# A change to a kernel

A Trainium2 kernel in raw Bass. Each change is traced through the code before it is run; then its result is given, and at the end why.

## The inputs

From the reference program:

~~~python
kernel_name = 'mk_cond_resid_d2_seqx_r2_710a6b'
~~~

The reference program's inputs, by name, type and shape:

~~~text
x: float32 [8, 512, 512]
cond_1024: float32 [8, 512]
mask_Bx1x1xS_ff0: float32 [8, 1, 1, 512]
L0_cond_c_attn_w: float32 [512, 1536]
L0_cond_c_attn_b: float32 [1536]
L0_cond_c_proj_w: float32 [512, 512]
L0_cond_c_proj_b: float32 [512]
L0_cond_uk_w: float32 [512, 512]
L0_cond_uk_b: float32 [512]
L0_cond_uv_w: float32 [512, 512]
L0_cond_uv_b: float32 [512]
L1_cond_Wx: float32 [512, 512]
L1_cond_Wh: float32 [512, 512]
L1_cond_b: float32 [512]
~~~

## The kernel

This version passes the check below. Parts that the changes do not touch are left out, as marked.

~~~python
from contextlib import ExitStack
import concourse.bass as bass
from concourse import mybir
P = 128
Q = 32
B = 8
S = 512
D = 512
H = 16
DH = D // H
C = D // P
HC = H // C
BLOCKS = S // P
PAIRS = B // 2
TRIPS = BLOCKS * PAIRS
UNITS = 2 * H
HEADS = TRIPS * UNITS
GROUPS = HEADS // HC
STEPS = S // (BLOCKS * PAIRS)
HALF = STEPS // 2
OUTS = S // HALF
SCALE = DH ** -0.5
ROOT = DH ** 0.5
BANK = 512
PROBS = 4
TURNED = 6
TILES = 2
VTILES = 3
TURN_LAG = 4
PV_LAG = 10
F32 = mybir.dt.float32
F32R = mybir.dt.float32r
ALU = mybir.AluOpType
ACT = mybir.ActivationFunctionType
AX = mybir.AxisListType
WEIGHT_LOADS = 16 * 2
SETUP_LOADS = 16 * 11
LAGS = {
    "DVE": {"xsplit": 0.7, "q": 0.7, "k": 0.7, "v": 0.2, "imgscore": 0.2, "score": 0.2, "turn": 0.2, "imgprob": 0.0,
            "total": 0.5, "norm": 0.2, "attnlow": 0.9, "proj": 0.2, "step": 0.1, "out": 0.2},
    "ACT": {"xsplit": 0.0, "q": 0.2, "k": 0.2, "score": 0.8, "turn": 0.2, "imgprob": 0.2, "imgturn": 0.2,
            "rowturn": 0.2, "norm": 0.6, "wx": 0.2, "x1n": 0.2, "step": 0.7},
    "POOL": {"mskload": 0.0, "keep": 0.2, "vstore": 1.0, "x1n": 0.8, "finished": 0.0, "out": 1.0},
    "SP": {"xload": 0.8, "vimgload": 0.5, "q": 1.3, "k": 1.3, "kqload": 0.0, "vload": 0.5},
}
DENSE_KINDS = ("q", "k", "v", "imgscore", "imgturn", "rowturn", "proj", "wx", "x1n", "out")
def block_of(g):
    return g // PAIRS
def main_order():
    out = []
    def project(g):
        return ([("xsplit", g, k, 0.0) for k in range(2)]
                + [e for c in (0, 1) for e in (("q", g, c, 1.4), ("k", g, c, 1.4), ("imgscore", g, c, 0.5))]
                + [("v", g, i, 1.4) for i in range(4)] + [("vstore", g, 0, 0.0)]
                + [e for c in (2, 3) for e in (("q", g, c, 1.4), ("k", g, c, 1.4), ("imgscore", g, c, 0.5))])
    def finish(g):
        last = "keep" if block_of(g) == BLOCKS - 1 else "wx"
        return ([("proj", g, c, 1.4) for c in range(C)] + [("xload", g + 2, 0, 0.0)] * (g + 2 < TRIPS)
                + [("x1n", g, e, 0.85) for e in range(2)]
                + [(last, g, c, 1.7 * (last == "wx")) for c in range(C)] + [("finished", g, 0, 0.0)])
    out += [("xload", 0, 0, 0.0), ("xload", 1, 0, 0.0), ("mskload", 0, 0, 0.0), ("mskload", 0, 1, 0.0),
            ("vimgload", 0, 0, 0.0), ("vimgload", 0, 1, 0.0)] + project(0)
    side, loads = [], [("kqload", group, 0, 0.0) for group in range(TILES)]
    loads += [("vload", group, 0, 0.0) for group in range(VTILES)]
    def flush():
        ready = {(kind, g, i) for kind, g, i, _ in out[-200:]}
        for load in list(loads):
            trip, c = load[1] // 8, load[1] % C
            after = ("k", trip, c) if load[0] == "kqload" else ("vstore", trip, 0)
            if after in ready or load[1] % 8 > C:
                out.append(load)
                loads.remove(load)
    for u in range(HEADS + 2 * H):
        g, h = divmod(u, UNITS)
        if h == 0 and g < TRIPS:
            out += side
            flush()
            side = project(g + 1) if g + 1 < TRIPS else []
        if h == 10 and g:
            side = finish(g - 1) + side
        block, h2 = divmod(u, H)
        if h2 == 8 and 0 < block <= 2 * TRIPS:
            out.append(("norm", block - 1, 0, 0.9))
            if block + 1 < 2 * TRIPS:
                out.append(("vimgload", (block + 1) // 2, (block + 1) % 2, 0.0))
        if h2 == 9 and 0 < block <= 2 * TRIPS:
            out.append(("attnlow", block - 1, 0, 0.0))
        p = block_of(min(g, TRIPS - 1))
        if u >= PV_LAG and (u - PV_LAG) % HC == 0 and u - PV_LAG < HEADS:
            v = u - PV_LAG
            out.append(("pv", v // HC, 0, 0.05 + 0.213 * (block_of(v // UNITS) + 1)))
            if v // HC + VTILES < GROUPS:
                loads.append(("vload", v // HC + VTILES, 0, 0.0))
        if TURN_LAG <= u < HEADS + TURN_LAG:
            v = u - TURN_LAG
            out.append(("turn", v, 0, 0.11 * (block_of(v // UNITS) + 1)))
        if u < HEADS:
            out.append(("score", u, 0, max(0.11, 0.053 * (p + 1)) + 0.06))
            if u % HC == HC - 1 and u // HC + TILES < GROUPS:
                loads.append(("kqload", u // HC + TILES, 0, 0.0))
            if h2 == 15 and block + 2 < 2 * TRIPS:
                out.append(("mskload", (block + 2) // 2, block % 2, 0.0))
        if 0 < block <= 2 * TRIPS:
            out += {1: [("imgprob", block - 1, 0, 0.0)], 2: [("total", block - 1, 0, 0.0)],
                    4: [("imgturn", block - 1, 0, 0.15)], 5: [("rowturn", block - 1, 0, 0.45)]}.get(h2, [])
        if g < TRIPS:
            room = UNITS - 1 - h
            take = len(side) if room == 0 else -(-len(side) // (room + 1))
            if h < 10 and g:
                take = 0
            out += side[:take]
            side = side[take:]
        else:
            out += side
            side = []
        flush()
    return out
def order():
    main = main_order()
    ends = {g: n for n, (kind, g, _, _) in enumerate(main) if kind == "finished"}
    begins = {}
    for n, (kind, g, _, _) in enumerate(main):
        if kind in ("wx", "keep"):
            begins.setdefault(g, n)
    place = {}
    for group in range((BLOCKS - 1) * PAIRS):
        first, last = ends[group + PAIRS - 1] + 1, begins[group + PAIRS]
        whole = sum(w for *_, w in main[first:last])
        done, n = 0.0, 0
        for at in range(first, last):
            done += main[at][3]
            while n < STEPS and done >= whole * (n + 0.5) / STEPS:
                place.setdefault(at, []).append(group * STEPS + n)
                n += 1
        assert n == STEPS
    plan = {name: [] for name in ("PE", "DVE", "ACT", "POOL", "SP")}
    clock = 0.0
    def put(kind, g, i, w):
        nonlocal clock
        plan["PE"].append((len(plan["PE"]), kind, g, i))
        clock += w
        for name, lags in LAGS.items():
            if kind in lags:
                plan[name].append((clock + lags[kind], kind, g, i))
    def step(t):
        put("step", t, 0, 0.85)
        if t % HALF == 1 and t > HALF:
            put("out", t // HALF - 1, 0, 0.5)
    for at, (kind, g, i, w) in enumerate(main):
        put(kind, g, i, w)
        for t in place.get(at, []):
            step(t)
    put("tail", 0, 0, 4.0)
    for t in range((BLOCKS - 1) * P, S):
        step(t)
        clock += 1.2
    put("out", OUTS - 1, 0, 0.5)
    return {name: [event[1:] for event in sorted(plan[name], key=lambda event: event[0])] for name in plan}
def attention_recurrence(nc, x, cond, mask, w_qkv, b_qk, b_v, w_proj, b_proj, uk_w, uk_b, uv_w, uv_b,
                         w_x, w_h, b_h, ident_in, causal_in, headmask_in, out):
    ORDER = order()
    JOB = {}
    for kind, g, i in ORDER["PE"]:
        if kind in DENSE_KINDS:
            JOB[kind, g, i] = len(JOB)
    with ExitStack() as ctx:
        def sb(name, shape, dt=F32):
            return ctx.enter_context(nc.sbuf_tensor(name, shape, dt))
        def sem(name):
            return ctx.enter_context(nc.semaphore(name))
# ... lines 171 to 173 left out
        wproj_lo = sb("wproj_lo", [P, C, D], F32R)
        wx = sb("wx", [P, C, D])
        wh = sb("wh", [P, C, D])
        bqk = sb("bqk", [P, 2, C])
# ... lines 178 to 203 left out
        total = sb("total", [P, 2, H])
# ... lines 205 to 215 left out
        dense = [ctx.enter_context(nc.psum_tensor(f"dense{i}", [P, BANK], F32)) for i in range(2)]
        scores = [ctx.enter_context(nc.psum_tensor(f"scores{i}", [P, BANK], F32)) for i in range(2)]
        turned = [ctx.enter_context(nc.psum_tensor(f"turned{i}", [P, BANK], F32)) for i in range(2)]
        pv = ctx.enter_context(nc.psum_tensor("pv", [P, BANK], F32))
        rec = ctx.enter_context(nc.psum_tensor("rec", [P, BANK], F32))
        vnew = vbuf[:, 0:2 * D].rearrange("p (e d) -> p e d", e=2)
# ... lines 222 to 244 left out
        kq_dram = nc.dram_tensor("kq_dram", [3, PAIRS, P, C, 2, P + S], F32, kind="Internal").ap()
        v_dram = nc.dram_tensor("v_dram", [B, S, D], F32, kind="Internal").ap()
        vimg_dram = nc.dram_tensor("vimg_dram", [B, H, D], F32, kind="Internal").ap()
        x1_dram = nc.dram_tensor("x1_dram", [B, S, D], F32, kind="Internal").ap()
# ... lines 249 to 263 left out
        vimg_loaded = [sem(f"vimg_loaded{e}") for e in range(2)]
        vimg_stored = sem("vimg_stored")
        mask_scaled = sem("mask_scaled")
        mask_ready = sem("mask_ready")
        q_high = sem("q_high")
        k_high = sem("k_high")
        q_stored = [sem(f"q_stored{i}") for i in range(2)]
        k_stored = [sem(f"k_stored{i}") for i in range(2)]
        tile_loaded = [sem(f"tile_loaded{i}") for i in range(TILES)]
        v_stored = sem("v_stored")
        v_loaded = [sem(f"v_loaded{i}") for i in range(VTILES)]
        dense_ready = sem("dense_ready")
        dense_copied = [sem(f"dense_copied{i}") for i in range(2)]
        scores_ready = sem("scores_ready")
        shifted_ready = sem("shifted_ready")
        probs_ready = sem("probs_ready")
        turned_ready = sem("turned_ready")
        turned_copied = [sem(f"turned_copied{i}") for i in range(2)]
        pv_done = sem("pv_done")
# ... lines 283 to 302 left out
        def folded(ap):
            return ap.rearrange("p (j f c) -> p f j c", j=C, f=C)
        def bank(kind, g, i):
            return dense[JOB[kind, g, i] % 2]
        def copied(kind, g, i):
            return dense_copied[JOB[kind, g, i] % 2]
        def wait_bank(eng, kind, g, i):
            n = JOB[kind, g, i]
            if n > 1:
                eng.wait_ge(dense_copied[n % 2], n // 2)
        def wait_dense(eng, kind, g, i):
            eng.wait_ge(dense_ready, JOB[kind, g, i] + 1)
        def wait_copied(eng, kind, g, i):
            n = JOB[kind, g, i]
            eng.wait_ge(dense_copied[n % 2], n // 2 + 1)
        def heads_tile(group):
            n = P + P * (block_of(group // 8) + 1)
            return kq_tiles[:, group % TILES, 0:HC * n].rearrange("p (j n) -> p j n", j=HC)
        def rec_bank(t):
            return scores[0] if t >= (BLOCKS - 1) * P and t % 2 == 0 else rec
        def split_product(out, hi, lo, moving_hi, moving_lo, first, last):
            pe = nc.tensor
            pe.matmul(out, hi, moving_hi, start=first, stop=False)
            pe.matmul(out, hi, moving_lo, start=False, stop=False)
            return pe.matmul(out, lo, moving_hi, start=False, stop=last)
        def halves(e):
            return [(slice(None), slice(C // 2 * k, C // 2 * (k + 1)), slice(P * e, P * e + P)) for k in range(2)]
        block = ctx.enter_context(nc.Block())
        @block.sync
        def _(sp):
            for tile, a in ((ident[:], ident_in), (cond_sb, cond), (ukb[:], uk_b), (headmask, headmask_in),
                            (bv[:], uv_b.rearrange("(a n) -> a n", a=1).broadcast_to([P, D])),
                            (bqk[:], b_qk), (bproj[:], b_proj), (bx[:], b_h), (causal[:], causal_in),
                            (uk_raw, uk_w), (uv_raw, uv_w)):
                sp.dma_start(tile, a).then_inc(setup_loaded, 16)
            for i in range(2 * C):
                f, half = divmod(i, 2)
                sp.dma_start(raw_qkv[i], w_qkv[:, f, W2 * half:W2 * (half + 1)]).then_inc(qkv_loaded[i], 16)
            sp.wait_ge(setup_turned, 2 * C)
            for c in range(C):
                sp.dma_start(raw_proj[c], w_proj[:, c, :]).then_inc(proj_loaded, 16)
            for kind, g, i in ORDER["SP"]:
                p, r = divmod(g, PAIRS)
                if kind == "xload":
                    if g > 1:
                        wait_copied(sp, "proj", g - 2, C - 2)
                        wait_copied(sp, "proj", g - 2, C - 1)
                    for k in range(2):
                        sp.dma_start(xin[:, g % 2, 2 * k:2 * k + 2, :], x[g, :, 2 * k:2 * k + 2, :]
                                     ).then_inc(x_loaded[g % 2][k], 16)
                elif kind == "vimgload":
                    if g == 0:
                        sp.wait_ge(vimg_stored, 16)
                    else:
                        sp.wait_ge(attn_summed, 2 * (g - 1) + i + 1)
                    sp.dma_start(vimg[:, i, :], vimg_dram[2 * r + i, :, :]).then_inc(vimg_loaded[i], 16)
                elif kind in ("q", "k"):
                    wait_copied(sp, kind, g, i)
                    if kind == "q":
                        parts, at, stored = (qs_hi, qs_hi, qs_lo), 0, q_stored
                    else:
                        parts, at, stored = (ks_hi, ks_lo, ks_hi), P * (p + 1), k_stored
                    for part, src in enumerate(parts):
                        sp.dma_start(kq_dram[part, r, :, i, :, at:at + P],
                                     src[:, i % 2, :].bitcast(F32).rearrange("p (e t) -> p e t", e=2)
                                     ).then_inc(stored[i % 2], 16)
                elif kind == "kqload":
                    trip, k = divmod(g, 8)
                    p, r = divmod(trip, PAIRS)
                    e, c = divmod(k, C)
                    sp.wait_ge(q_stored[c % 2], 48 * (2 * trip + c // 2 + 1))
                    sp.wait_ge(k_stored[c % 2], 48 * (2 * trip + c // 2 + 1))
                    if g >= TILES:
                        sp.wait_ge(scores_ready, HC * (g - TILES + 1))
                    for part in range(3):
                        sp.dma_start(heads_tile(g)[Q * part:Q * part + Q].bitcast(F32),
                                     kq_dram[part, r, :, c, e, 0:P + P * (p + 1)]
                                     .rearrange("(j d) t -> d j t", d=Q)).then_inc(tile_loaded[g % TILES], 16)
                elif kind == "vload":
                    trip, k = divmod(g, 8)
                    p, r = divmod(trip, PAIRS)
                    e, c = divmod(k, C)
                    sp.wait_ge(v_stored, 32 * (trip + 1))
                    if g >= VTILES:
                        sp.wait_ge(pv_done, g - VTILES + 1)
                    sp.dma_start(vtile[g % VTILES][:, 0:p + 1, :],
                                 v_dram[2 * r + e, 0:P * (p + 1), P * c:P * c + P]
                                 .rearrange("(n q) d -> q n d", q=P)).then_inc(v_loaded[g % VTILES], 16)
        @block.gpsimd
        def _(pool):
            pool.wait_ge(image_ready, 2)
            pool.dma_start(vimg_dram.rearrange("b h d -> (b h) d"), vimg_heads).then_inc(vimg_stored, 16)
            pool.dma_start(bv[:], b_v.rearrange("(a n) -> a n", a=1).broadcast_to([P, D])).then_inc(bv_loaded, 16)
            for tile, w in ((wx, w_x), (wh, w_h)):
                pool.dma_start(tile[:], w).then_inc(weights_loaded, 16)
            pool.wait_ge(setup_loaded, SETUP_LOADS)
            def load_x1(o):
                b, at = divmod(o * HALF, P)
                pool.wait_ge(x1_stored, 32 * PAIRS * (b + 1))
                if o:
                    pool.wait_ge(out_stored, 16 * o)
                pool.dma_start(x1out[:], x1_dram[:, P * b + at:P * b + at + HALF, :]).then_inc(x1out_loaded, 16)
            for kind, g, i in ORDER["POOL"]:
                p, r = divmod(g, PAIRS)
                if kind == "mskload":
                    if g == 0:
                        pool.wait_ge(low_ready, 2 * C)
                    else:
                        pool.wait_ge(shifted_ready, UNITS * (g - 1) + H * (i + 1))
                    pool.dma_start(msk[:, i, 0:P * (p + 1)], mask[2 * r + i, 0, 0:1, 0:P * (p + 1)]
                                   .broadcast_to([P, P * (p + 1)])).then_inc(msk_loaded[i], 16)
                    pool.wait_ge(msk_loaded[i], 16 * (g + 1))
                    pool.tensor_scalar(msk[:, i, 0:P * (p + 1)], msk[:, i, 0:P * (p + 1)], ROOT, None,
                                       ALU.mult).then_inc(mask_scaled, 1)
                    pool.wait_ge(mask_scaled, 2 * g + i + 1)
                    pool.tensor_tensor(msk[:, i, P * p:P * (p + 1)], msk[:, i, P * p:P * (p + 1)],
                                       causal[:], ALU.add).then_inc(mask_ready, 1)
                elif kind == "keep":
                    wait_copied(pool, "proj", g, C - 2)
                    wait_copied(pool, "proj", g, C - 1)
                    if i == 0:
                        pool.wait_ge(pre_ready, STEPS * (g - PAIRS + 1))
                    pool.tensor_copy(x1kept[:, :, r, :, i, :, :],
                                     x1T[:, i, :].rearrange("p (e a k t) -> p a k e t", e=2, a=PAIRS, k=2)
                                     ).then_inc(x1_kept, 1)
                elif kind == "vstore":
                    for n in range(4):
                        wait_copied(pool, "v", g, n)
                    for e in range(2):
                        pool.dma_start(v_dram[2 * r + e, P * p:P * p + P, :], vnew[:, e, :]).then_inc(v_stored, 16)
                elif kind == "x1n":
                    wait_copied(pool, "x1n", g, i)
                    pool.dma_start(x1_dram[2 * r + i, P * p:P * p + P, :], x1nat[:, i, :]).then_inc(x1_stored, 16)
                elif kind == "finished" and g == PAIRS - 1:
                    load_x1(0)
                elif kind == "out":
                    wait_copied(pool, "out", g, 0)
                    pool.dma_start(out[:, g * HALF:(g + 1) * HALF, :], x1out[:]).then_inc(out_stored, 16)
                    if g + 1 < OUTS:
                        load_x1(g + 1)
            pool.wait_ge(out_stored, 16 * OUTS)
            pool.wait_ge(v_stored, 32 * TRIPS)
            pool.wait_ge(x1_stored, 32 * TRIPS)
            pool.wait_ge(vimg_stored, 16)
        @block.scalar
        def _(act):
            for i in range(2 * C):
                f, half = divmod(i, 2)
                act.wait_ge(qkv_loaded[i], 16)
                act.copy(wqkv_hi[:, f, W2 * half:W2 * (half + 1)], raw_qkv[i]).then_inc(high_ready, 1)
            act.wait_ge(setup_loaded, SETUP_LOADS)
            act.wait_ge(proj_loaded, 16 * C)
            for c in range(C):
                act.copy(wproj_hi[:, c, :], raw_proj[c]).then_inc(high_ready, 1)
            for kind, g, i in ORDER["ACT"]:
                p, r = divmod(g, PAIRS)
                if kind == "xsplit":
                    act.wait_ge(x_loaded[g % 2][i], 16 * (g // 2 + 1))
                    if g:
                        wait_dense(act, "v", g - 1, 3)
                    act.copy(xT_hi[:, 2 * i:2 * i + 2, :], xin[:, g % 2, 2 * i:2 * i + 2, :]).then_inc(xT_high, 1)
                elif kind in ("q", "k"):
                    wait_dense(act, kind, g, i)
                    n = 2 * g + i // 2
                    if kind == "q":
                        hi, t, stored, high = qs_hi, 0, q_stored, q_high
                        if g or i > 1:
                            wait_dense(act, "imgscore", *((g, i - 2) if i > 1 else (g - 1, i + 2)))
                    else:
                        hi, t, stored, high = ks_hi, 1, k_stored, k_high
                    if n:
# ... lines 474 to 505 left out
                elif kind == "wx":
                    wait_dense(act, kind, g, i)
                    if i == 0 and g >= PAIRS:
                        act.wait_ge(pre_ready, STEPS * (g - PAIRS + 1))
                    cells = xw[:, r, :, i] if p % 2 == 0 else xw[:, :, r, i]
                    act.activation(cells.rearrange("p g e t -> p g e t"),
# ... lines 512 to 524 left out
        def _(dve):
            def split_qkv(i):
                f, half = divmod(i, 2)
                part = slice(W2 * half, W2 * (half + 1))
                dve.wait_ge(high_ready, i + 1)
                dve.tensor_tensor(wqkv_lo[:, f, part], raw_qkv[i], wqkv_hi[:, f, part].bitcast(F32), ALU.subtract
                                  ).then_inc(low_ready, 1)
# ... lines 532 to 547 left out
            for j in range(HC):
                rows = slice(Q * j, Q * j + Q)
                dve.tensor_tensor(kimg[rows, :, :, j], scores[1][rows, 0:C * B].rearrange("p (c b) -> p c b", c=C),
                                  ukb[rows, :].unsqueeze(2).broadcast_to([Q, C, B]), ALU.add).then_inc(kimg_ready, 1)
            dve.wait_ge(kimg_ready, HC)
            dve.tensor_scalar(kimg[:], kimg[:], -SCALE, None, ALU.mult).then_inc(kimg_ready, 1)
# ... lines 554 to 560 left out
            dve.wait_ge(setup_product, 2)
            dve.tensor_tensor(vimg_all, turned[0][:, :], bv[:], ALU.add).then_inc(image_ready, 1)
            dve.wait_ge(image_ready, 1)
            dve.tensor_tensor(vimg_heads, vimg_all, headmask, ALU.mult).then_inc(image_ready, 1)
            for c in range(C):
                dve.wait_ge(high_ready, 2 * C + c + 1)
                dve.tensor_tensor(wproj_lo[:, c, :], raw_proj[c], wproj_hi[:, c, :].bitcast(F32), ALU.subtract
                                  ).then_inc(low_ready, 1)
            def set_out(r, half):
                dve.tensor_copy(x1step[:, half].rearrange("p f b t -> p f (b t)")
                                .rearrange("p f (g u) -> p g f u", g=PAIRS),
                                x1kept[:, r, :, half].rearrange("p g f e t -> p g f (e t)")
                                ).then_inc(x1_set_out, 1)
            for kind, g, i in ORDER["DVE"]:
                p, r = divmod(g, PAIRS)
                if kind == "xsplit":
                    half = slice(2 * i, 2 * i + 2)
                    dve.wait_ge(xT_high, 2 * g + i + 1)
                    dve.tensor_tensor(xT_lo[:, half, :], xin[:, g % 2, half, :], xT_hi[:, half, :].bitcast(F32), ALU.subtract
                                      ).then_inc(xT_low, 1)
                elif kind in ("q", "k"):
                    high, hi, lo, t = (q_high, qs_hi, qs_lo, 0) if kind == "q" else (k_high, ks_hi, ks_lo, 1)
                    dve.wait_ge(high, C * g + i + 1)
                    dve.scalar_tensor_tensor(out=lo[:, i % 2, :], in0=bank(kind, g, i)[:, 0:2 * P],
                                             scalar=bqk[:, t, i:i + 1], in1=hi[:, i % 2, :].bitcast(F32),
                                             op0=ALU.add, op1=ALU.subtract).then_inc(copied(kind, g, i), 1)
                elif kind == "v":
                    wait_dense(dve, kind, g, i)
                    if i == 0:
                        dve.wait_ge(bv_loaded, 16)
                        if g:
                            dve.wait_ge(v_stored, 32 * g)
                    e, half = divmod(i, 2)
                    cols = slice(half * D // 2, (half + 1) * D // 2)
                    dve.tensor_tensor(vnew[:, e, cols], bank(kind, g, i)[:, 0:D // 2], bv[:, cols], ALU.add
                                      ).then_inc(copied(kind, g, i), 1)
                elif kind == "imgscore":
                    wait_dense(dve, kind, g, i)
                    dve.tensor_reduce(nimg[:, g % 2, :, HC * i:HC * i + HC],
                                      bank(kind, g, i)[:, 0:4 * HC].rearrange("p (e k j) -> p e j k", e=2, k=2),
                                      AX.X, ALU.add).then_inc(copied(kind, g, i), 1)
                elif kind == "score":
                    trip, u = divmod(g, UNITS)
                    n = P * (block_of(trip) + 1)
                    e, h = divmod(u, H)
                    dve.wait_ge(scores_ready, g + 1)
                    if g >= PROBS:
                        dve.wait_ge(turned_ready, g - PROBS + 1)
                    if h == 0:
                        dve.wait_ge(mask_ready, 2 * trip + e + 1)
                        wait_copied(dve, "imgscore", trip, C - 2)
                        wait_copied(dve, "imgscore", trip, C - 1)
                    dve.tensor_tensor_reduce(out=probs[:, g % PROBS, 0:n], in0=scores[g % 2][:, 0:n],
                                             in1=msk[:, e, 0:n], scale=-SCALE, scalar=nimg[:, trip % 2, e, h:h + 1],
                                             op0=ALU.add, op1=ALU.min, accum_out=nmax[:, e, h:h + 1]
                                             ).then_inc(shifted_ready, 1)
                elif kind == "turn" and g % 2 == 0:
                    n = P * (block_of(g // UNITS) + 1)
                    dve.wait_ge(turned_ready, g + 1)
                    if g >= TURNED:
                        dve.wait_ge(pv_done, (g - TURNED) // HC + 1)
                    dve.tensor_copy(probsT[:, g % TURNED, 0:n], turned[0][:, 0:n]).then_inc(turned_copied[0], 1)
                elif kind == "imgprob":
                    e = g % 2
                    dve.wait_ge(shifted_ready, H * (g + 1))
                    dve.tensor_tensor(dimg[:, e, :], nmax[:, e, :], nimg[:, g // 2 % 2, e, :], ALU.subtract).then_inc(dimg_ready, 1)
                elif kind == "total":
                    e = g % 2
                    dve.wait_ge(pimg_ready, g + 1)
                    dve.wait_ge(probs_ready, H * (g + 1))
                    dve.tensor_tensor(total[:, e, :], rowsum[:, e, :], pimg[:, e, :], ALU.add).then_inc(total_ready, 1)
                    dve.wait_ge(total_ready, g + 1)
                    dve.reciprocal(rinv[:, e, :], total[:, e, :]).then_inc(recip_ready, 1)
                    dve.wait_ge(recip_ready, g + 1)
                    if g > 1:
# ... lines 636 to 638 left out
                    dve.tensor_copy(rinvx, rinv[:, e, :].unsqueeze(2).broadcast_to([P, H, Q])).then_inc(rinv_ready, 1)
                elif kind == "norm":
                    dve.wait_ge(attn_summed, g + 1)
                    wait_copied(dve, "rowturn", g, 0)
                    if g > 1 and g % 2 == 0:
                        trip = g // 2 - 1
                        if block_of(trip) == BLOCKS - 1:
                            wait_dense(dve, "x1n", trip, 1)
                            dve.wait_ge(x1_kept, C * (trip - (BLOCKS - 1) * PAIRS + 1))
                        else:
                            wait_dense(dve, "wx", trip, C - 1)
                    for mine in halves(g % 2):
                        chunks = mine[1]
                        dve.tensor_tensor(x1T[mine], pv[:, :].rearrange("p (c q) -> p c q", c=C)[:, chunks, :],
                                          rbc[:, chunks, :], ALU.mult).then_inc(attn_ready, 1)
                elif kind == "attnlow":
                    for k, mine in enumerate(halves(g % 2)):
                        dve.wait_ge(attn_high, 2 * g + k + 1)
                        dve.tensor_tensor(attnT_lo[mine], x1T[mine], attnT_hi[mine].bitcast(F32),
                                          ALU.subtract).then_inc(attn_split, 1)
                elif kind == "proj":
                    wait_dense(dve, kind, g, i)
                    dve.scalar_tensor_tensor(out=x1T[:, i, :], in0=bank(kind, g, i)[:, 0:2 * P],
                                             scalar=bproj[:, i:i + 1], in1=xin[:, g % 2, i, :], op0=ALU.add, op1=ALU.add
                                             ).then_inc(copied(kind, g, i), 1)
                elif kind == "step":
                    b, s = divmod(g, P)
                    r, s = divmod(s, STEPS)
                    if g == (BLOCKS - 1) * P:
                        dve.wait_ge(x1_kept, C * PAIRS)
                        dve.wait_ge(v_stored, 32 * TRIPS)
                    elif g % P == 0:
                        for c in (C - 2, C - 1):
                            wait_copied(dve, "wx", b * PAIRS + PAIRS - 1, c)
                    if b == BLOCKS - 1 and s == 0:
                        set_out(r, 0)
                    dve.wait_ge(rec_ready, g + 1)
                    dve.transpose(pre_all, rec_bank(g)[:, 0:P]).then_inc(rec_turned, 1)
                    dve.wait_ge(rec_turned, g + 1)
                    if b == BLOCKS - 1:
                        dve.tensor_tensor(pre[:, :, 0:B], pre[:, :, 0:B],
                                          bx[:].unsqueeze(2).broadcast_to([P, C, B]), ALU.add).then_inc(pre_ready, 1)
                        if s == 0:
                            set_out(r, 1)
                    else:
                        cells = xw[:, :, r, :, :, s] if b % 2 == 0 else xw[:, r, :, :, :, s]
                        sums = pre[:, :, 0:B].rearrange("p f (b e) -> p f b e", e=2)
                        dve.tensor_tensor(sums, sums, cells.rearrange("p a f e -> p f a e"), ALU.add).then_inc(pre_ready, 1)
                elif kind == "out":
                    wait_dense(dve, kind, g, 0)
                    dve.wait_ge(x1out_loaded, 16 * (g + 1))
                    dve.tensor_tensor(folded(x1out[:]),
                                      bank(kind, g, 0)[:, :].rearrange("p (f j c) -> p f j c", f=C, j=C),
                                      folded(x1out[:]), ALU.add).then_inc(copied(kind, g, 0), 1)
        @block.tensor
        def _(pe):
            pe.wait_ge(setup_loaded, SETUP_LOADS)
            for e, (raw, banks) in enumerate(((uk_raw, scores + turned), (uv_raw, dense + [pv, scores[1]]))):
                for f in range(C):
                    if (e, f) == (1, C - 1):
# ... lines 699 to 721 left out
            for kind, g, i in ORDER["PE"]:
# ... lines 723 to 753 left out
                elif kind == "score":
# ... lines 755 to 757 left out
                    if j == 0:
                        pe.wait_ge(tile_loaded[group % TILES], 48 * (group // TILES + 1))
                    if g > 1:
                        pe.wait_ge(shifted_ready, g - 1)
                    pe.matmul(scores[g % 2][:, 0:n], heads_tile(group)[0:3 * Q, j, 0:P],
                              heads_tile(group)[0:3 * Q, j, P:P + n], start=True, stop=True).then_inc(scores_ready, 1)
                elif kind == "turn":
                    p = block_of(g // UNITS)
# ... lines 766 to 771 left out
                elif kind == "pv":
                    p = block_of(g // 8)
                    c = g % C
                    for parity in range(2):
                        pe.wait_ge(turned_copied[parity], 2 * g + 2)
                    pe.wait_ge(v_loaded[g % VTILES], 16 * (g // VTILES + 1))
                    if c == 0 and g:
                        pe.wait_ge(attn_ready, 2 * (g // C))
# ... lines 780 to 795 left out
                elif kind == "norm":
                    wait_copied(pe, "imgturn", g, 0)
                    pe.wait_ge(vimg_loaded[g % 2], 16 * (g // 2 + 1))
                    for c in range(C):
# ... lines 800 to 819 left out
                elif kind == "x1n":
                    if i == 0:
                        wait_copied(pe, "proj", g, C - 2)
                        wait_copied(pe, "proj", g, C - 1)
                    for f in range(C):
                        last = pe.transpose(d[:, P * f:P * f + P], x1T[:, f, P * i:P * i + P], ident[:])
                    last.then_inc(dense_ready, 1)
                elif kind == "step":
# ... lines 828 to 830 left out
                    if tail:
                        half = g // HALF % 2
                        if g % HALF == 0:
                            pe.wait_ge(x1_set_out, g // HALF - (BLOCKS - 1) * P // HALF + 1)
                        pe.wait_ge(rec_turned, g - 1)
                        for f in range(C):
# ... lines 837 to 854 left out
def kernel(x, cond_1024, mask_Bx1x1xS_ff0, L0_cond_c_attn_w, L0_cond_c_attn_b, L0_cond_c_proj_w,
# ... lines 856 to 867 left out
    def folded(a, axis):
        axis %= a.ndim
        cut = a.reshape(a.shape[:axis] + (C, C, Q) + a.shape[axis + 1:])
        return np.swapaxes(cut, axis, axis + 1).reshape(a.shape)
    def chunked(a):
        return np.swapaxes(a.reshape((C, P) + a.shape[1:]), 0, 1)
# ... lines 874 to 889 left out
    aps = {name: nc.dram_tensor(name, a.shape, mybir.dt.from_np(a.dtype), kind="ExternalInput").ap()
           for name, a in arrays.items()}
    out = nc.dram_tensor("out", (B, S, D), F32, kind="ExternalOutput").ap()
# ... lines 893 to 895 left out
~~~

## The check

Each version is built for the chip and then run in the instruction-level simulator with its race detector on. The run must end, and the outputs must be finite and agree with the reference within bounds. A version can fail by a data race, a semaphore race, a deadlock, NaN or inf, wrong values, a read of memory that it has not written, or a refusal by the build. The simulator fills memory that was never written with NaN and refuses most reads of bytes that still belong to an earlier tile. The race detector takes semaphore waits and drains, with what follows from them, as order. Queue order serves between TensorE's matmuls and transposes, except in the row-tile case below; on another engine it does not order a compute instruction's write after an earlier compute instruction's read, whatever the distance. It also counts as data races, when nothing orders them, two engines on one PSUM bank and 32-partition quadrant, reads included; two matmuls from different row tiles of one tiling mode into one bank and quadrant; and two Pool instructions in which different Q7 cores both read or both write the same 16 partitions, the cores being counted from each operand's start partition. A wait on an engine's compute instruction covers its earlier compute instructions. Most reads of SBUF or PSUM bytes last written under another tensor's name are refused, padding included.

## Change 1, to the kernel above

~~~diff
--- before.py
+++ after.py
@@ -41,79 +41,76 @@
     "ACT": {"xsplit": 0.0, "q": 0.2, "k": 0.2, "score": 0.8, "turn": 0.2, "imgprob": 0.2, "imgturn": 0.2,
             "rowturn": 0.2, "norm": 0.6, "wx": 0.2, "x1n": 0.2, "step": 0.7},
     "POOL": {"mskload": 0.0, "keep": 0.2, "vstore": 1.0, "x1n": 0.8, "finished": 0.0, "out": 1.0},
-    "SP": {"xload": 0.8, "vimgload": 0.5, "q": 1.3, "k": 1.3, "kqload": 0.0, "vload": 0.5},
+    "SP": {"xload": -0.1, "vimgload": 0.5, "q": 1.3, "k": 1.3, "kqload": 0.0, "vload": 0.5},
 }
 DENSE_KINDS = ("q", "k", "v", "imgscore", "imgturn", "rowturn", "proj", "wx", "x1n", "out")
 def block_of(g):
     return g // PAIRS
 def main_order():
-    out = []
-    def project(g):
-        return ([("xsplit", g, k, 0.0) for k in range(2)]
-                + [e for c in (0, 1) for e in (("q", g, c, 1.4), ("k", g, c, 1.4), ("imgscore", g, c, 0.5))]
-                + [("v", g, i, 1.4) for i in range(4)] + [("vstore", g, 0, 0.0)]
-                + [e for c in (2, 3) for e in (("q", g, c, 1.4), ("k", g, c, 1.4), ("imgscore", g, c, 0.5))])
+    out, seen, loads = [], set(), [("kqload", group, 0, 0.0) for group in range(TILES)]
+    loads += [("vload", group, 0, 0.0) for group in range(VTILES)]
+    def emit(events):
+        for event in events:
+            out.append(event)
+            seen.add(event[:3])
+            for load in list(loads):
+                trip, k = divmod(load[1], 8)
+                if (("k", trip, k % C) if load[0] == "kqload" else ("vstore", trip, k // C)) in seen:
+                    out.append(load)
+                    loads.remove(load)
+    def chunk(g, c):
+        return [("q", g, c, 1.5), ("k", g, c, 1.5), ("imgscore", g, c, 0.5)]
+    def values(g, e):
+        return [("v", g, 2 * e, 1.5), ("v", g, 2 * e + 1, 1.5), ("vstore", g, e, 0.0)]
+    def begin(g):
+        return [("xsplit", g, k, 0.0) for k in range(2)]
     def finish(g):
         last = "keep" if block_of(g) == BLOCKS - 1 else "wx"
-        return ([("proj", g, c, 1.4) for c in range(C)] + [("xload", g + 2, 0, 0.0)] * (g + 2 < TRIPS)
-                + [("x1n", g, e, 0.85) for e in range(2)]
-                + [(last, g, c, 1.7 * (last == "wx")) for c in range(C)] + [("finished", g, 0, 0.0)])
-    out += [("xload", 0, 0, 0.0), ("xload", 1, 0, 0.0), ("mskload", 0, 0, 0.0), ("mskload", 0, 1, 0.0),
-            ("vimgload", 0, 0, 0.0), ("vimgload", 0, 1, 0.0)] + project(0)
-    side, loads = [], [("kqload", group, 0, 0.0) for group in range(TILES)]
-    loads += [("vload", group, 0, 0.0) for group in range(VTILES)]
-    def flush():
-        ready = {(kind, g, i) for kind, g, i, _ in out[-200:]}
-        for load in list(loads):
-            trip, c = load[1] // 8, load[1] % C
-            after = ("k", trip, c) if load[0] == "kqload" else ("vstore", trip, 0)
-            if after in ready or load[1] % 8 > C:
-                out.append(load)
-                loads.remove(load)
+        return ([("proj", g, c, 1.5) for c in range(C)] + [("xload", g + 2, 0, 0.0)] * (g + 2 < TRIPS)
+                + [("x1n", g, e, 0.55) for e in range(2)]
+                + [(last, g, c, 1.8 * (last == "wx")) for c in range(C)] + [("finished", g, 0, 0.0)])
+    emit([("xload", 0, 0, 0.0), ("xload", 1, 0, 0.0), ("mskload", 0, 0, 0.0), ("mskload", 0, 1, 0.0),
+          ("vimgload", 0, 0, 0.0), ("vimgload", 0, 1, 0.0)] + begin(0) + chunk(0, 0) + chunk(0, 1) + chunk(0, 2))
+    side, until = [], 0
     for u in range(HEADS + 2 * H):
         g, h = divmod(u, UNITS)
+        block, h2 = divmod(u, H)
         if h == 0 and g < TRIPS:
-            out += side
-            flush()
-            side = project(g + 1) if g + 1 < TRIPS else []
-        if h == 10 and g:
-            side = finish(g - 1) + side
-        block, h2 = divmod(u, H)
+            side, until = values(g, 0) + chunk(g, 3) + values(g, 1), 9
+        if h == 10:
+            side, until = [], UNITS - 1
+            if g + 1 < TRIPS:
+                side += begin(g + 1)
+            if 0 < g <= TRIPS:
+                side += finish(g - 1)
+            if g + 1 < TRIPS:
+                side += chunk(g + 1, 0) + chunk(g + 1, 1) + chunk(g + 1, 2)
         if h2 == 8 and 0 < block <= 2 * TRIPS:
-            out.append(("norm", block - 1, 0, 0.9))
+            emit([("norm", block - 1, 0, 0.9)])
             if block + 1 < 2 * TRIPS:
-                out.append(("vimgload", (block + 1) // 2, (block + 1) % 2, 0.0))
+                emit([("vimgload", (block + 1) // 2, (block + 1) % 2, 0.0)])
         if h2 == 9 and 0 < block <= 2 * TRIPS:
-            out.append(("attnlow", block - 1, 0, 0.0))
-        p = block_of(min(g, TRIPS - 1))
+            emit([("attnlow", block - 1, 0, 0.0)])
         if u >= PV_LAG and (u - PV_LAG) % HC == 0 and u - PV_LAG < HEADS:
-            v = u - PV_LAG
-            out.append(("pv", v // HC, 0, 0.05 + 0.213 * (block_of(v // UNITS) + 1)))
-            if v // HC + VTILES < GROUPS:
-                loads.append(("vload", v // HC + VTILES, 0, 0.0))
+            v = (u - PV_LAG) // HC
+            if v + VTILES < GROUPS:
+                loads.append(("vload", v + VTILES, 0, 0.0))
+            emit([("pv", v, 0, 0.1 + 0.213 * (block_of(v // 8) + 1))])
         if TURN_LAG <= u < HEADS + TURN_LAG:
             v = u - TURN_LAG
-            out.append(("turn", v, 0, 0.11 * (block_of(v // UNITS) + 1)))
+            emit([("turn", v, 0, 0.05 + 0.11 * (block_of(v // UNITS) + 1))])
         if u < HEADS:
-            out.append(("score", u, 0, max(0.11, 0.053 * (p + 1)) + 0.06))
             if u % HC == HC - 1 and u // HC + TILES < GROUPS:
                 loads.append(("kqload", u // HC + TILES, 0, 0.0))
+            emit([("score", u, 0, max(0.11, 0.053 * (block_of(g) + 1)) + 0.1)])
             if h2 == 15 and block + 2 < 2 * TRIPS:
-                out.append(("mskload", (block + 2) // 2, block % 2, 0.0))
+                emit([("mskload", (block + 2) // 2, block % 2, 0.0)])
         if 0 < block <= 2 * TRIPS:
-            out += {1: [("imgprob", block - 1, 0, 0.0)], 2: [("total", block - 1, 0, 0.0)],
-                    4: [("imgturn", block - 1, 0, 0.15)], 5: [("rowturn", block - 1, 0, 0.45)]}.get(h2, [])
-        if g < TRIPS:
-            room = UNITS - 1 - h
-            take = len(side) if room == 0 else -(-len(side) // (room + 1))
-            if h < 10 and g:
-                take = 0
-            out += side[:take]
-            side = side[take:]
-        else:
-            out += side
-            side = []
-        flush()
+            emit({1: [("imgprob", block - 1, 0, 0.0)], 2: [("total", block - 1, 0, 0.0)],
+                  4: [("imgturn", block - 1, 0, 0.15)], 5: [("rowturn", block - 1, 0, 0.5)]}.get(h2, []))
+        take = len(side) if g >= TRIPS or h >= until else -(-len(side) // (until + 1 - h))
+        emit(side[:take])
+        side = side[take:]
     return out
 def order():
     main = main_order()
@@ -123,16 +120,17 @@
         if kind in ("wx", "keep"):
             begins.setdefault(g, n)
     place = {}
-    for group in range((BLOCKS - 1) * PAIRS):
-        first, last = ends[group + PAIRS - 1] + 1, begins[group + PAIRS]
+    for b in range(BLOCKS - 1):
+        first, last = ends[(b + 1) * PAIRS - 1] + 1, begins[(b + 2) * PAIRS - 1]
         whole = sum(w for *_, w in main[first:last])
         done, n = 0.0, 0
         for at in range(first, last):
             done += main[at][3]
-            while n < STEPS and done >= whole * (n + 0.5) / STEPS:
-                place.setdefault(at, []).append(group * STEPS + n)
+            while n < P and (done >= whole * (n + 0.5) / P
+                             or at + 1 == begins.get((b + 1) * PAIRS + n // STEPS)):
+                place.setdefault(at, []).append(b * P + n)
                 n += 1
-        assert n == STEPS
+        assert n == P
     plan = {name: [] for name in ("PE", "DVE", "ACT", "POOL", "SP")}
     clock = 0.0
     def put(kind, g, i, w):
@@ -143,7 +141,7 @@
             if kind in lags:
                 plan[name].append((clock + lags[kind], kind, g, i))
     def step(t):
-        put("step", t, 0, 0.85)
+        put("step", t, 0, 1.05)
         if t % HALF == 1 and t > HALF:
             put("out", t // HALF - 1, 0, 0.5)
     for at, (kind, g, i, w) in enumerate(main):
@@ -382,7 +380,7 @@
                     trip, k = divmod(g, 8)
                     p, r = divmod(trip, PAIRS)
                     e, c = divmod(k, C)
-                    sp.wait_ge(v_stored, 32 * (trip + 1))
+                    sp.wait_ge(v_stored, 32 * trip + 16 * (e + 1))
                     if g >= VTILES:
                         sp.wait_ge(pv_done, g - VTILES + 1)
                     sp.dma_start(vtile[g % VTILES][:, 0:p + 1, :],
@@ -426,10 +424,9 @@
                                      x1T[:, i, :].rearrange("p (e a k t) -> p a k e t", e=2, a=PAIRS, k=2)
                                      ).then_inc(x1_kept, 1)
                 elif kind == "vstore":
-                    for n in range(4):
-                        wait_copied(pool, "v", g, n)
-                    for e in range(2):
-                        pool.dma_start(v_dram[2 * r + e, P * p:P * p + P, :], vnew[:, e, :]).then_inc(v_stored, 16)
+                    for n in range(2):
+                        wait_copied(pool, "v", g, 2 * i + n)
+                    pool.dma_start(v_dram[2 * r + i, P * p:P * p + P, :], vnew[:, i, :]).then_inc(v_stored, 16)
                 elif kind == "x1n":
                     wait_copied(pool, "x1n", g, i)
                     pool.dma_start(x1_dram[2 * r + i, P * p:P * p + P, :], x1nat[:, i, :]).then_inc(x1_stored, 16)
@@ -608,8 +605,8 @@
                         dve.wait_ge(turned_ready, g - PROBS + 1)
                     if h == 0:
                         dve.wait_ge(mask_ready, 2 * trip + e + 1)
-                        wait_copied(dve, "imgscore", trip, C - 2)
-                        wait_copied(dve, "imgscore", trip, C - 1)
+                    if h % HC == 0:
+                        wait_copied(dve, "imgscore", trip, h // HC)
                     dve.tensor_tensor_reduce(out=probs[:, g % PROBS, 0:n], in0=scores[g % 2][:, 0:n],
                                              in1=msk[:, e, 0:n], scale=-SCALE, scalar=nimg[:, trip % 2, e, h:h + 1],
                                              op0=ALU.add, op1=ALU.min, accum_out=nmax[:, e, h:h + 1]
~~~

### Trace

1. The hunks, in diff order:
 - `LAGS`: SP `xload` goes from 0.8 to -0.1. This alters only the place of that event in the SP queue.
 - `main_order`: the event order is rebuilt. `project` is split into `begin`, `chunk` and `values`; `vstore` now occurs twice per trip; loads are released inside `emit`. It touches the queues of all engines and the `JOB` numbers.
 - `order`: recurrence steps are placed per block instead of per group.
 - `step`: weight 0.85 becomes 1.05.
 - SP `vload`: the wait on `v_stored` becomes `32 * trip + 16 * (e + 1)`.
 - Pool `vstore`: one DMA per event, for half `i`.
 - DVE `score`: the `imgscore` waits go per chunk.

2. Step placement. `ACT` `wx` of trip g waits `pre_ready >= STEPS * (g - PAIRS + 1)`, with TRIPS = 16 and STEPS = 32. For b = 0, does the order put 32 steps before `begins[4]`? At `at + 1 == begins[4]` the inner loop runs while `n // STEPS` is 0, so n reaches 32. The same happens at `begins[5]` (64) and `begins[6]` (96), and at `last = begins[7]` (128). The line `at + 1 == begins.get((b + 1) * PAIRS + n // STEPS)` closes this, and `assert n == P` holds.

3. Score waits. `nimg[:, trip % 2, e, h:h + 1]` for h = 4 to 7 comes from imgscore chunk 1, and the `h % HC == 0` wait names chunk `h // HC` before the first such h. With e = 1 the wait repeats, already met. imgscore(g,3) is emitted by h = 5 and first needed at h = 12, so DVE does not wait on its own later work. Closed.

4. `vstore` data. Half i of `vnew` is written by v jobs 2i and 2i+1 (`e, half = divmod(i, 2)`), and Pool waits for exactly those. The reuse guard on DVE is `dve.wait_ge(v_stored, 32 * g)` at i == 0, and two DMAs of 16 per trip still give 32. Data and totals agree.

5. The `vload` wait. For trip 0, e = 0 the wait is now `v_stored >= 16`; for e = 1 it is 32. Can anything but the e = 0 store supply those 16? Trip 0 has nine side events with `until = 9`, so one goes out per u: v0 (u=0), v1, vstore 0 (u=2), q3, k3, imgscore (u=5), v2 (u=6), v3 (u=7), vstore 1 (u=8). Vloads 0, 1 and 2 are released at vstore 0.

 Pool issues vstore 1 after `wait_copied(pool, "v", 0, 2)` and `(…, 3)`. No printed Pool line waits for the completion of vstore 0 in between.

6. Could vstore 1 be held indirectly until SP has passed its wait? SP runs vload 0 and then kqload 2 (released near u = 3), so `tile_loaded[0] >= 96` does imply that SP passed the wait. PE needs that count at score 8. But v2 and v3 follow scores 6 and 7, which belong to group 1, and kqload 1 was released with k(0,1), ahead of vload 0 on SP. ACT's q and k for chunk 3 reuse the slots of chunk 1, whose stores come earlier on SP than vload 0. DVE's `turn` waits `pv_done` only from g >= 6, emitted at u = 10. Neither PE, DVE nor Pool therefore needs vload 0 before issuing vstore 1, as far as the printed lines show (some PE and ACT lines are left out).

7. So both stores may be in flight on one semaphore while SP waits for 16. The Trainium skill's DMA page states that a DMA's 16 increments come from up to 16 engines that finish independently, and that with two DMAs in flight on one semaphore a wait for the first one's count can pass on the second one's early increments. Nothing orders DMAs across the engines. Sixteen counts can thus be, for example, 12 from store 0 and 4 from store 1, and vload 0 then reads rows of `v_dram[0]` that are still unwritten.

 Before the change, the wait was `32 * (trip + 1)`, the sum of both stores, and the next trip's stores were held behind `v_stored >= 32 * g`. No partial count existed. The other DMA semaphores printed are either split per slot (`x_loaded[g % 2][k]`, `qkv_loaded[i]`) or awaited in full. This is a wait that different increments can meet, and it appears in trip 0.

8. The `xsplit` order. At h = 10 the side list is `begin(g + 1)`, then `finish(g - 1)`. `xload(g + 1)` lies inside `finish(g - 1)`, after the four proj events. For g = 1 (u = 42) the list is xsplit(2,0), xsplit(2,1), proj(0,0..3), xload(2), x1n, wx, finished, then nine chunk events: 23 in all. The take is ceil(23/22) = 2, so both xsplits go out at u = 42.

9. Does DVE run proj(0,·) before xsplit(2)? DVE keys are T + 0.7 for xsplit. At u = 43 turn adds 0.16, score 0.21 and proj(0,0) 1.5, giving T + 1.87 + 0.2 = T + 2.07. xsplit(2) is therefore first on DVE. It waits `xT_high >= 5`, raised by ACT's xsplit(2,0), which waits `x_loaded[0][0] >= 32`. SP's xload(2) raises that after `wait_copied(sp, "proj", 0, C - 2)` and `C - 1`, which DVE increments only in its later `proj` events. Could another copy in the same bank lift that count instead? PE's `wait_bank` holds later jobs in the bank until proj is copied. The circle DVE → ACT → SP → DVE closes. The SP lag of -0.1 moves only SP's own place and does not break it.

10. Remaining places. `kqload` is released on seeing `("k", trip, k % C)`; k(g,3) goes out at h = 4, before its scores at h = 12. Shapes and memory spaces do not change, so no operand becomes illegal and no space is added.

11. Weighing. Two faults stand. The shared partial wait on `v_stored` lies in trip 0, around u = 2 to 8, and the missing order is structural on every schedule; the detector judges order rather than luck of timing. The circle over `xin` is equally certain but begins at u = 42 in trip 1, after the trip 0 wait and stores have already run. The forecast is that the semaphore race is reported first. A deadlock is the main alternative, should the detector accept two Pool-queue stores as ordered or report only at the end.

Verdict before the run: it fails with a semaphore race (chance of passing: 2 in 100).

### Result

The version deadlocked.

~~~text
DeadlockException: Deadlock detected!
simulate(): machine quiescent with 51 timeline(s) still parked — deadlock:
  core 0 I-12531: parked on SemWait { wait: SyncWait { sync_type: semaphore, id: 137, ant_name: Some("tile_loaded0"), wait_mode: sem_ge_imm, wait_value: Some(48), wait_reg: None }, receive_overhead_ns: 29 }
  core 0 I-
~~~

## Trying a fix

The printed line, before the cut, is the PE wait of score 0: `tile_loaded[0]` at 48, raised by `kqload` 0. The new `emit` releases that load right after `k` (0, 0), at clock 3.0. SP sorts `kqload` at 3.0 + 0.0 but `k` at 3.0 + 1.3. SP therefore waits for `k_stored[0]` at 48 before its own stores. The old flush came after all of `project(0)`. A `kqload` lag above 1.3 keeps every such load behind its store and the early release.

Two faults lie behind it. `begin(g + 1)` precedes `finish(g - 1)`, whose `proj` copies `xload` (g + 1) needs (steps 8 and 9), so `finish` must lead. Both `vstore` DMAs share `v_stored` (step 7); a Pool wait between them orders the counts and leaves the other waits alone.

~~~diff
--- before.py
+++ after.py
@@ -42,5 +42,5 @@
             "rowturn": 0.2, "norm": 0.6, "wx": 0.2, "x1n": 0.2, "step": 0.7},
     "POOL": {"mskload": 0.0, "keep": 0.2, "vstore": 1.0, "x1n": 0.8, "finished": 0.0, "out": 1.0},
-    "SP": {"xload": -0.1, "vimgload": 0.5, "q": 1.3, "k": 1.3, "kqload": 0.0, "vload": 0.5},
+    "SP": {"xload": -0.1, "vimgload": 0.5, "q": 1.3, "k": 1.3, "kqload": 1.4, "vload": 0.5},
 }
 DENSE_KINDS = ("q", "k", "v", "imgscore", "imgturn", "rowturn", "proj", "wx", "x1n", "out")
@@ -80,10 +80,8 @@
         if h == 10:
             side, until = [], UNITS - 1
-            if g + 1 < TRIPS:
-                side += begin(g + 1)
             if 0 < g <= TRIPS:
                 side += finish(g - 1)
             if g + 1 < TRIPS:
-                side += chunk(g + 1, 0) + chunk(g + 1, 1) + chunk(g + 1, 2)
+                side += begin(g + 1) + chunk(g + 1, 0) + chunk(g + 1, 1) + chunk(g + 1, 2)
         if h2 == 8 and 0 < block <= 2 * TRIPS:
             emit([("norm", block - 1, 0, 0.9)])
@@ -427,4 +425,6 @@
                     for n in range(2):
                         wait_copied(pool, "v", g, 2 * i + n)
+                    if i:
+                        pool.wait_ge(v_stored, 32 * g + 16)
                     pool.dma_start(v_dram[2 * r + i, P * p:P * p + P, :], vnew[:, i, :]).then_inc(v_stored, 16)
                 elif kind == "x1n":
~~~

SP now issues the `k` stores 0.1 ahead of the earliest load that needs them. `xload` (2) comes before `xsplit` (2), and the second store's increments follow the first 16, so a wait for 16 cannot be met by a mixture. Totals and space stay the same. The new risk is the later `kqload` place: `vload`, `xload` and `vimgload` may overtake it, though none found waits for scores that need it. Left-out PE and ACT waits remain the main doubt. Chance of passing: 77 in 100.

The patched version passed the check.

The run confirms that the patched version passes; it was not run on a chip. It cures the SP cycle and keeps the early release. No run shows either of the other two faults, and no hunk was tested alone. The Pool wait adds more order than needed: store 1 of a trip is no longer in flight together with store 0, an overlap that one semaphore per half would keep.

## Why change 1 failed

The deciding rule is in the code: `order` sorts the events of DVE, ACT, POOL and SP by `clock + lags[kind]`, and one engine's waits and DMA issues run in list order. The Trainium skill's DMA page places semaphore waits on the issuing sequencer, so a chip would hang too.

In the earlier passing kernel the `kqload` lag was also 0.0. There the late `flush()` alone protected the first loads, as it put them long past both k keys.

The trace in hindsight. Step 10 went wrong: "`kqload` is released on seeing `("k", trip, k % C)`" was compared only with the scores. It assumed that release after the k event also means a place after the k store on SP. The `LAGS` line and the sort in `order` show the opposite.

Step 6 built on this by letting SP run past `kqload` 0 and 1. Its "SP runs vload 0 and then kqload 2" is false by the same sort: if vstore 0 is placed at clock T, vload 0 has the key T + 0.5, while `kqload` 2 follows score 3 (weight 0.21) and has the key T + 0.21. So `tile_loaded[0] >= 96` does not imply that SP passed the `v_stored` wait, though the step's conclusion that vstore 1 is not held does not suffer.

Step 11 is false as well: "the trip 0 wait and stores have already run". Score 0 precedes v0 on PE, so neither named fault is reached here.

Both named faults follow by steps 7 and 9 as far as the printed lines show; some PE and ACT lines are left out. The patched version has neither: Pool waits for store 0 before it issues store 1, and `finish(g - 1)` puts the proj and `xload` events ahead of xsplit.

To carry over. When a change moves an event closer to its producer in a list that is then sorted by per-kind lags, compute both keys on each engine that issues both, and check that no wait precedes an increment of the same engine that it needs in order to pass.
